# A change to a kernel

A Trainium2 kernel in raw Bass for eight cores. Each change is traced through the code before it is run; then its result is given, and at the end why.

## The inputs

From the reference program:

~~~python
kernel_name = 'mk_recurrent_d1_jaxref_r8_4ffe1e'
~~~

The reference program's inputs, by name, type and shape, before any split over the cores:

~~~text
L0_attn_hidden_states: float32 [1, 1024, 512]
L0_attn_q_a_w: float32 [512, 192]
L0_attn_q_a_norm_w: float32 [192]
L0_attn_q_b_w: float32 [192, 6144]
L0_attn_kv_a_w: float32 [512, 128]
L0_attn_kv_a_norm_w: float32 [64]
L0_attn_kv_b_w: float32 [64, 8192]
L0_attn_o_w: float32 [4096, 512]
L0_attn_idx_wq_w: float32 [512, 2048]
L0_attn_idx_wk_w: float32 [512, 128]
L0_attn_idx_weights_w: float32 [512, 16]
L0_ffn_W_base: float32 [512, 512]
L0_ffn_b_base: float32 [512]
L0_ffn_W_router: float32 [8, 512]
L0_ffn_lora_A: float32 [8, 16, 512]
L0_ffn_lora_B: float32 [8, 512, 16]
~~~

## The kernel

This version passes the check below. Parts that the changes do not touch are left out, as marked.

~~~python
from contextlib import ExitStack
import concourse.bass as bass
from concourse import mybir
F32 = mybir.dt.float32
F32R = mybir.dt.float32r
F16 = mybir.dt.float16
BF16 = mybir.dt.bfloat16
I32 = mybir.dt.int32
U32 = mybir.dt.uint32
ALU = mybir.AluOpType
ACT = mybir.ActivationFunctionType
AX = mybir.AxisListType.X
NCORES = 8
P = 128
S, HID = 1024, 512
NT = S // P
HC = HID // P
H, NOPE, ROPE, VD = 32, 128, 64, 128
QR, KVR = 192, 64
Q2 = QR - P
IH, ID, TOPK = 16, 128, 128
E, R = 8, 16
EPS = 1e-5
ROWS = S // NCORES
NQ, RB = 8, ROWS // 8
ORDER = [0, 7, 1, 6, 2, 5, 3, 4]
HALF = ROWS // 2
NHP = IH // 2
NGRP, GH = 4, 8
NB, BH = 4, 8
BP = BH // 2
TILES = NGRP * NQ
CIW, CRT, CLO = QR, QR + IH, QR + IH + E
NOWN = CLO + E * R
SCALE = float(NOPE + ROPE) ** -0.5
IW_SCALE = float(IH) ** -0.5 * float(ID) ** -0.5
LORA_SCALE = 2.0
FUTURE = -3.0e38
TAKEN = -3.4e38
BAR = -3.2e38
MASKED = -1.0e30
ROUNDS = TOPK // 8
SWAP = [i ^ 1 for i in range(32)]
NBUF = 4
SRING = 6
def extent(b):
    return P * (b + 1)
def block_of(i):
    return ORDER[i % NQ]
def mask_at(b):
    return sum(extent(k) for k in range(b))
def chunks_of(b):
    n = b + 1
    return [(0, n)] if n <= 4 else [(0, (n + 1) // 2), ((n + 1) // 2, n // 2)]
CHUNKS = [(i, b0, nb) for i in range(TILES) for b0, nb in chunks_of(block_of(i))]
FIRST_CHUNK = [min(n for n, c in enumerate(CHUNKS) if c[0] == i) for i in range(TILES)]
LAST_CHUNK = [max(n for n, c in enumerate(CHUNKS) if c[0] == i) for i in range(TILES)]
MASK_PIECES = [(b, lo, min(lo + 512, extent(b))) for b in ORDER for lo in range(0, extent(b), 512)]
MASK_DONE = {b: max(m for m, piece in enumerate(MASK_PIECES) if piece[0] == b) + 1 for b in ORDER}
LATE_BATCHES = (2, 3)
NPAIR = H // 2
ROPE_AFTER = 10
EARLY_PAIRS = 14
def attention_plan():
    chunks = [[n for n, c in enumerate(CHUNKS) if c[0] == i] for i in range(TILES)]
    fill_at = {}
    for k, b in enumerate(LATE_BATCHES):
        for at, what in ((0, "pe"), (2, "c"), (3, "ph")):
            fill_at.setdefault(at + 4 * k, []).append((what, b))
    for k, pair in enumerate(range(EARLY_PAIRS, NPAIR)):
        fill_at.setdefault(5 + 3 * k, []).append(("vo", pair))
    for g in range(NGRP):
        work = [("ot", g)] + [("f", g, j) for j in range(GH // 2) if g < NGRP - 1]
        for at, w in zip((0, 1, 3, 5, 7), work):
            fill_at.setdefault(NQ * (g + 1) + 1 + at, []).append(w)
    def scores(i):
        masks = [("m", m) for m, piece in enumerate(MASK_PIECES) if piece[0] == ORDER[i]] if i < NQ else []
        return [("s", i)] + masks
    plan = [w for k in (0, 1) for i in (0, 1) for w in scores(i) if (w[0] == "m") == k] + fill_at.pop(0)
    for i in range(TILES + 1):
        fill = fill_at.pop(i, [])
        if i < TILES:
            plan += [("t", n) for n in chunks[i]]
        plan += fill[:1]
        if i + 2 < TILES:
            plan += scores(i + 2)
        if i:
            plan += [("av", n) for n in chunks[i - 1]]
        plan += fill[1:]
    for at in sorted(fill_at):
        plan += fill_at[at]
    return plan
PLAN = attention_plan()
RING = ("m", "t", "ot", "vo")
RING_USES = [w for w in PLAN if w[0] in RING]
def build(nc, A):
    with ExitStack() as ctx:
        def sb(name, shape, dt=F32):
            return ctx.enter_context(nc.sbuf_tensor(name, shape, dt))
        def sem(name):
            return ctx.enter_context(nc.semaphore(name))
        ps = ctx.enter_context(nc.psum_tensor("ps", [P, 8, 512], F32))
        xown = sb("xown", [P, HID])
        xoT = sb("xoT", [P, HC, P])
        wearly = sb("wearly", [P, HC * NOWN + 2 * HC * P])
        wown = wearly[:, 0:HC * NOWN].rearrange("p (c n) -> p c n", c=HC)
        ikw = wearly[:, HC * NOWN:HC * (NOWN + P)].rearrange("p (c n) -> p c n", c=HC)
        kvw = wearly[:, HC * (NOWN + P):].rearrange("p (c n) -> p c n", c=HC)
        xreg = sb("xreg", [P, NT * HID])
        treg = sb("treg", [P, HC * S])
        ireg = sb("ireg", [P, HC * IH * ID])
        hreg = sb("hreg", [P, 2, BH * 256])
        pairw = sb("pairw", [P, 2, 2, BP * P])
        Wc = sb("Wc", [P, 2, 2, BP * P])
        Kh = [sb(f"K{k}h", [P, S], F32R) for k in "TF"]
        Kl = [sb(f"K{k}l", [P, S], F32R) for k in "TF"]
        Vhl = sb("Vhl", [P, NT, 2, KVR], F16)
        Qh = sb("Qh", [P, H * P], F32R)
        Ql = sb("Ql", [P, H * P], F32R)
        qT = sb("qT", [P, 2, P])
        acc = sb("acc", [P, S])
        Sm = sb("Sm", [P, 2, S])
        maskb = sb("maskb", [P, S], BF16)
        ident = sb("ident", [P, P])
        Sel = sb("Sel", [P, NQ, P], BF16)
        pj = sb("pj", [P, NOWN])
        qn = sb("qn", [P, QR])
        hwsb = sb("hwsb", [P, E * R])
        hwT = sb("hwT", [P, P])
        ropeC = sb("ropeC", [P, P])
        ropeS = sb("ropeS", [P, P])
        OT = pairw[:, 0, :, :]
        rowpos = sb("rowpos", [P, 3])
        wkcol = sb("wkcol", [P, 3])
        cf, m1, m2 = (sb(n, [P, BP * P]) for n in ("cf", "m1", "m2"))
        small = sb("small", [P, 304])
        den = sb("den", [P, TILES])
        rden = sb("rden", [P, TILES])
        nmax = sb("nmax", [P, TILES])
        top8 = sb("top8", [P, 8])
        xin = xreg[:, :].rearrange("p (t d) -> p t d", t=NT)
        WbT = xreg[:, 0:HC * HID].rearrange("p (c n) -> p c n", c=HC)
        at = HC * HID
        loraB = xreg[:, at:at + HID]; at += HID
        pjk = xreg[:, at:at + NT * P].rearrange("p (t n) -> p t n", t=NT); at += NT * P
        ktab = xreg[:, at:at + NT * ROPE].rearrange("p (t a n) -> p t a n", t=NT, a=2); at += NT * ROPE
        assert at <= NT * HID
        mrep = xreg[:, 0:mask_at(NQ) // 2].bitcast(BF16)
        assert mask_at(NQ) // 2 <= HC * HID + HID
        xnT = treg[:, :].rearrange("p (c s) -> p c s", c=HC)
        Kf = treg[:, 0:4 * 512].rearrange("p (a n) -> p a n", a=4)
        Pr = [treg[:, S:S + 512], treg[:, 0:S]]
        PTh = treg[:, 2 * S:2 * S + NBUF * 256].bitcast(F16).rearrange("p (a n) -> p a n", a=NBUF)
        PTl = treg[:, 3 * S:3 * S + NBUF * 256].bitcast(F16).rearrange("p (a n) -> p a n", a=NBUF)
        iqw = ireg[:, :].rearrange("p (j c n) -> p j c n", j=4, c=HC)
        Wvo = ireg[:, :].rearrange("p (k n) -> p k n", k=NPAIR)
        VOW = 2 * (HID + KVR)
        vow = [ireg[:, HC * IH * ID - (5 - k) * VOW:HC * IH * ID - (4 - k) * VOW] for k in range(5)]
        vow += [hreg[:, :, :].rearrange("p a n -> p (a n)")[:, k * VOW:(k + 1) * VOW] for k in range(3)]
        vow += [xreg[:, HC * HID + HID:HC * HID + HID + VOW]]
        headw = [hreg[:, k, :].rearrange("p (h n) -> p h n", h=BH) for k in range(2)]
        iqh, iql = Qh[:, 0:IH * P], Ql[:, 0:IH * P]
# ... lines 163 to 169 left out
        Sm2 = [Sm[:, 1, 0:512], Sm[:, 0, :]]
        xnown = Sm[:, 1, 0:HID]
        cmask = sb("cmask", [P, P], BF16)
        On = sb("On", [P, NQ, KVR])
        wqb = sb("wqb", [P, QR])
        bias = wearly[:, 0:HID]
        zbuf = wearly[:, HID:2 * HID]
        ebuf = wearly[:, 2 * HID:3 * HID]
        gate = zbuf
        yout = ebuf
        Qv = [q[:, :].rearrange("p (g b h r) -> p g b h r", g=NGRP, b=NQ, h=GH) for q in (Qh, Ql)]
        (s_xo, s_wown, s_ikw, s_kvw, s_const, s_wkcol, s_bias, s_wb) = map(
            sem, "s_xo s_wown s_ikw s_kvw s_const s_wkcol s_bias s_wb".split())
        s_x = [sem(f"s_x{k}") for k in range(4)]
        s_iqw = [sem(f"s_iqw{k}") for k in range(4)]
        s_pairw = [sem(f"s_pairw{k}") for k in range(2)]
        s_headw = [sem(f"s_headw{k}") for k in range(2)]
        s_vow = [sem(f"s_vow{k}") for k in range(len(vow))]
        s_out = sem("s_out")
        (s_init, s_ident, s_keypos, s_bn, s_mv, s_var, s_sd, s_rs, s_xn, s_xna, s_xt, s_xc, s_pj, s_pjc, s_vec, s_pool,
         s_ik, s_ikh, s_ikl, s_iq, s_iqh, s_iql, s_sc, s_relu, s_acc, s_upper, s_index) = map(sem, (
             "s_init s_ident s_keypos s_bn s_mv s_var s_sd s_rs s_xn s_xna s_xt s_xc s_pj s_pjc s_vec s_pool "
             "s_ik s_ikh s_ikl s_iq s_iqh s_iql s_sc s_relu s_acc s_upper s_index").split())
        (s_sq, s_ms, s_rt, s_qn, s_hw, s_logit, s_ex, s_qt, s_qtc, s_ckv, s_ckvc, s_ksq, s_kms, s_krt, s_krec, s_rk, s_lat, s_lat2, s_krope,
         s_vh, s_v, s_kt, s_kth, s_ktf, s_ktl, s_wc, s_wcc, s_c, s_cf, s_ch, s_cl, s_pe, s_rot, s_rope, s_ph, s_pl,
         s_ffn, s_zc, s_z, s_e, s_e1, s_re, s_top, s_mask, s_mrep, s_mrepc) = map(sem, (
             "s_sq s_ms s_rt s_qn s_hw s_logit s_ex s_qt s_qtc s_ckv s_ckvc s_ksq s_kms s_krt s_krec s_rk s_lat s_lat2 s_krope "
             "s_vh s_v s_kt s_kth s_ktf s_ktl s_wc s_wcc s_c s_cf s_ch s_cl s_pe s_rot s_rope s_ph s_pl "
             "s_ffn s_zc s_z s_e s_e1 s_re s_top s_mask s_mrep s_mrepc").split())
        (s_s, s_masked, s_exp, s_pt, s_hi, s_lo, s_av, s_rden, s_on, s_ott, s_ot, s_vo, s_voc, s_f, s_last, s_y) = map(sem, (
            "s_s s_masked s_exp s_pt s_hi s_lo s_av s_rden s_on s_ott s_ot s_vo s_voc s_f s_last s_y").split())
        s_zero = sem("s_zero")
        block = ctx.enter_context(nc.Block())
        WCB = [(2, 3), (4, 5)]
        CB, PB = (6, 6, 7, 7), (7, 1, 7, 7)
        VOB = [7] + [(7, 0, 1)[p % 3] for p in range(NPAIR - 1)]
        FFNB = 0
        KTB = (2, 3, 4, 5)
        SBANK = [slice(2, 3), slice(0, 2)]
        TBANK, OBANK, FBANK, LASTBANK = (4, 5, 6), 3, 7, (0, 1)
        def places(b, part):
            hs = slice((b % 2) * BP, (b % 2) * BP + BP)
            even = slice(0, 64) if part == 0 else slice(64, P)
            odd = slice(64, P) if part == 0 else slice(0, 64)
            return (even, 2 * (b // 2), hs), (odd, 2 * (b // 2) + 1, hs)
        VOW_AT = (0, 1, 2, 3, 4, 8, 5, 6, 7, 2, 3, 4, 5, 6, 7, 8)
        VOW_LOADS = [VOW_AT[:p].count(at) + 1 for p, at in enumerate(VOW_AT)]
        VOW_FREE = [max((k for k in range(p) if VOW_AT[k] == at), default=None) for p, at in enumerate(VOW_AT)]
        IQB = (5, 6, 0, 1)
        LN_GROUPS = ((0, 1), (1, 5), (5, 9))
        LN_ACT = (3, 4, 7, 8)
        UNITS = [(hp, half, lo) for hp in range(NHP) for half, lo in ((0, 0), (1, 0), (1, 512))]
        @block.sync
        def _(sp):
            sp.dma_start(xown[:, :], A["xown"]).then_inc(s_xo, 16)
            sp.dma_start(wown, A["wown"]).then_inc(s_wown, 16)
            xv = A["x"].rearrange("(t p) d -> p t d", p=P)
            def key_rows(k):
                sp.dma_start(xin[:, 2 * k:2 * k + 2, :], xv[:, 2 * k:2 * k + 2, :]).then_inc(s_x[k], 16)
            def index_weights(j):
                sp.dma_start(iqw[:, j], A["iqw"][j]).then_inc(s_iqw[j], 16)
            key_rows(0)
            key_rows(1)
            index_weights(0)
            key_rows(2)
            sp.dma_start(ikw, A["ikw"]).then_inc(s_ikw, 16)
            key_rows(3)
            for dst, src in ((wqb[:, :], A["wq_norm"].partition_broadcast(P)), (ropeC[:, :], A["ropeC"]), (ropeS[:, :], A["ropeS"]),
                             (rowpos[:, :], A["rowpos"])):
                sp.dma_start(dst, src).then_inc(s_const, 16)
            for j in range(1, 4):
                index_weights(j)
            sp.dma_start(kvw, A["kvw"]).then_inc(s_kvw, 16)
            sp.wait_ge(s_init, 2)
            for half in range(2):
                for col in (half, 2):
                    sp.dma_start(wkcol[half * KVR:(half + 1) * KVR, col:col + 1],
                                 A["wkv_norm"].rearrange("(n a) -> n a", a=1)).then_inc(s_wkcol, 16)
            sp.wait_ge(s_xt, NT + 1)
            sp.dma_start(ktab, A["ktab"]).then_inc(s_wb, 16)
            for b in range(2):
                sp.dma_start(headw[b], A["headw"][b]).then_inc(s_headw[b], 16)
                sp.dma_start(pairw[:, b], A["pairw"][b]).then_inc(s_pairw[b], 16)
            sp.dma_start(WbT, A["WbT"]).then_inc(s_wb, 16)
            sp.dma_start(loraB, A["lora_B"]).then_inc(s_wb, 16)
            sp.wait_ge(s_pj, 1)
            sp.dma_start(bias, A["b_base"].partition_broadcast(P)).then_inc(s_bias, 16)
            def vo_weights(p):
                sp.dma_start(vow[VOW_AT[p]], A["vow"][p]).then_inc(s_vow[VOW_AT[p]], 16)
            sp.wait_ge(s_iq, 4)
            for p in range(5):
                vo_weights(p)
            for b in LATE_BATCHES:
                sp.wait_ge(s_wc, b - 1)
                sp.dma_start(headw[b % 2], A["headw"][b]).then_inc(s_headw[b % 2], 16)
            for b in LATE_BATCHES:
                sp.wait_ge(s_pe, b - 1)
                sp.dma_start(pairw[:, b % 2], A["pairw"][b]).then_inc(s_pairw[b % 2], 16)
            sp.wait_ge(s_lat, NT)
            sp.wait_ge(s_krope, 1)
            vo_weights(5)
            sp.wait_ge(s_wc, NB)
            for p in range(6, 9):
                vo_weights(p)
            for p in range(9, NPAIR):
                sp.wait_ge(s_vo, VOW_FREE[p] + 1)
                vo_weights(p)
            for k in range(2):
                sp.wait_ge(s_y, k + 1)
                sp.dma_start(A["out"][:, k * 256:(k + 1) * 256], yout[:, k * 256:(k + 1) * 256]).then_inc(s_out, 16)
            sp.wait_ge(s_out, 32)
        @block.gpsimd
        def _(pool):
            G = nc.gpsimd
            links = [0]
            def link(ins):
                links[0] += 1
                ins.then_inc(s_pool, 1)
                pool.wait_ge(s_pool, links[0])
            G.memset(ident[:, :], 0.0).then_inc(s_init, 1)
            G.memset(wkcol[:, :], 1.0).then_inc(s_init, 1)
            pool.wait_ge(s_init, 1)
            G.affine_select(out=ident[:, :], in_=ident[:, :], compare_op=ALU.not_equal, fill=1.0,
                            base=0, pattern=[[-1, P]], channel_multiplier=1).then_inc(s_ident, 1)
            G.iota(keypos.bitcast(I32), pattern=[[1, S]], base=0, channel_multiplier=0).then_inc(s_keypos, 1)
            G.iota(small[:, 280:288].bitcast(I32), pattern=[[1, E]], base=0, channel_multiplier=0).then_inc(s_keypos, 1)
            pool.wait_ge(s_ident, 1)
            G.tensor_copy(Sel[:, :, :].rearrange("p b (h r) -> p b h r", h=GH),
                          ident[:, :].rearrange("p (b r) -> p b r", b=NQ).unsqueeze(2).broadcast_to([P, NQ, GH, RB])).then_inc(s_init, 1)
            link(G.memset(acc[0:HALF, 512:S], FUTURE))
            G.memset(qT[Q2:P, 1, :], 0.0).then_inc(s_zero, 1)
            pool.wait_ge(s_zero, 1)
            G.memset(Wc[Q2:P, :, 1, :], 0.0).then_inc(s_zero, 1)
            pool.wait_ge(s_zero, 2)
            def low_queries(b, part, full, s_high, s_low):
                pool.wait_ge(s_high, 2 * b + 2)
                for k, (pp, g, hs) in enumerate(places(b, part)):
                    G.tensor_tensor(Qv[1][pp, g, :, hs, :].rearrange("p b h r -> p h b r"),
                                    full[pp, :].rearrange("p (h b r) -> p h b r", h=BP, b=NQ),
                                    Qv[0][pp, g, :, hs, :].bitcast(F32).rearrange("p b h r -> p h b r"), ALU.subtract).then_inc(s_low, 1)
                    pool.wait_ge(s_low, 2 * b + k + 1)
            def rotate(b):
                m2v = m2[:, :].rearrange("p (h n) -> p h n", h=BP)
                pool.wait_ge(s_rot, 2 * b + 2)
                link(G.tensor_tensor(m2v, m2v, ropeS[:, :].unsqueeze(1).broadcast_to([P, BP, P]), ALU.mult))
                G.tensor_tensor(m1[:, :], m1[:, :], m2[:, :], ALU.add).then_inc(s_rope, 1)
                pool.wait_ge(s_rope, b + 1)
            def queries(b):
                rotate(b)
                low_queries(b, 0, cf, s_ch, s_cl)
                low_queries(b, 1, m1, s_ph, s_pl)
            pool.wait_ge(s_ckvc, 2)
            pool.wait_ge(s_index, 1)
            pool.wait_ge(s_wb, 48)
            kp = pjk[:, :, KVR:P].rearrange("p t (i a) -> p t i a", a=2)
            ro = kbuf[:, :, KVR:P].rearrange("p t (i a) -> p t i a", a=2)
            kt4 = kcross.rearrange("p t (i a) -> p t i a", a=2)
            cos, sin = ktab[:, :, 0, :], ktab[:, :, 1, :]
# ... lines 328 to 330 left out
            link(G.tensor_tensor(kt4[:, :, :, 1], kp[:, :, :, 0], sin, ALU.mult))
            G.tensor_tensor(ro[:, :, :, 0], ro[:, :, :, 0], kt4[:, :, :, 0], ALU.subtract)
            G.tensor_tensor(ro[:, :, :, 1], ro[:, :, :, 1], kt4[:, :, :, 1], ALU.add).then_inc(s_krope, 1)
            pool.wait_ge(s_kms, 1)
            pool.wait_ge(s_krec, 1)
            kms, krec, kr = small[:, 216:224], small[:, 232:240], small[:, 200:208]
            link(G.tensor_tensor(kr, krec, krec, ALU.mult))
            link(G.tensor_tensor(kr, kr, kms, ALU.mult))
            link(G.tensor_scalar(kr, kr, -0.5, 1.5, ALU.mult, ALU.add))
            G.tensor_tensor(kr, kr, krec, ALU.mult).then_inc(s_rk, 1)
            pool.wait_ge(s_vh, 1)
            pool.wait_ge(s_lat, NT)
            G.tensor_tensor(Vhl[:, :, 1, :], kbuf[:, :, 0:KVR], Vhl[:, :, 0, :], ALU.subtract).then_inc(s_v, 1)
            pool.wait_ge(s_v, 1)
            queries(0)
            for k in range(4):
                cols = slice((k % 2) * 512, (k % 2) * 512 + 512)
                pool.wait_ge(s_kth, k + 1)
                pool.wait_ge(s_ktf, k + 1)
                G.tensor_tensor(Kl[k // 2][:, cols], Kf[:, k, :], Kh[k // 2][:, cols].bitcast(F32), ALU.subtract).then_inc(s_ktl, 1)
                pool.wait_ge(s_ktl, k + 1)
            pool.wait_ge(s_zc, 1)
            pool.wait_ge(s_bias, 16)
            G.tensor_tensor(zbuf, zbuf, bias, ALU.add).then_inc(s_z, 1)
            pool.wait_ge(s_z, 1)
            queries(1)
            pool.wait_ge(s_e, 1)
            G.tensor_scalar(ebuf, ebuf, 1.0, None, ALU.add).then_inc(s_e1, 1)
            pool.wait_ge(s_e1, 1)
            for b in LATE_BATCHES:
                queries(b)
        @block.scalar
        def _(act):
            def copy(out, in_):
                return nc.scalar.activation(out, in_, ACT.Copy)
            def deviation(k):
                lo, hi = LN_GROUPS[k]
                act.wait_ge(s_var, k + 1)
                nc.scalar.activation(small[:, 32 + lo:32 + hi], small[:, 20 + lo:20 + hi], ACT.Sqrt).then_inc(s_sd, 1)
            def transposed(t):
                act.wait_ge(s_xt, t + 1)
                src = ps[:, t % 2, :].rearrange("p (c n) -> p c n", c=HC)
                copy(xoT[:, :, :] if t == 0 else xnT[:, :, (t - 1) * P:t * P], src).then_inc(s_xc, 1)
            def normed(t, group):
                act.wait_ge(s_rs, group)
                nc.scalar.activation(xin[:, t - 1, :], xin[:, t - 1, :], ACT.Identity, scale=small[:, 128 + t:129 + t],
                                     bias=small[:, 240 + t:241 + t]).then_inc(s_xna, 1)
            def index_queries(j):
                act.wait_ge(s_iq, j + 1)
                copy(iqh[:, j * 512:(j + 1) * 512], ps[:, IQB[j], :]).then_inc(s_iqh, 1)
# ... lines 381 to 411 left out
            def index_heads(lo, hi):
                for u in range(3 * lo, 3 * hi):
                    act.wait_ge(s_sc, u + 1)
                    b = 2 + u % SRING
                    nc.scalar.activation(ps[:, b, :], ps[:, b, :], ACT.Relu).then_inc(s_relu, 1)
# ... lines 417 to 430 left out
            for t in range(NT):
                nc.scalar.activation(ktmp[:, t, :], pjk[:, t, 0:KVR], ACT.Square, accum_out=small[:, 208 + t:209 + t]).then_inc(s_ksq, 1)
            def products(b):
                act.wait_ge(s_wc, b + 1)
                if b >= 2:
                    act.wait_ge(s_c, b - 1)
                copy(Wc[:, b % 2, 0, :], ps[:, WCB[b % 2][0], :]).then_inc(s_wcc, 1)
                for a in range(2):
                    n = BP // 2 * P
                    copy(Wc[0:Q2, b % 2, 1, a * n:(a + 1) * n], ps[a * Q2:(a + 1) * Q2, WCB[b % 2][1], 0:n]).then_inc(s_wcc, 1)
            def high(b, part, full):
                for pp, g, hs in places(b, part):
                    copy(Qv[0][pp, g, :, hs, :].rearrange("p b h r -> p h b r"),
                         full[pp, :].rearrange("p (h b r) -> p h b r", h=BP, b=NQ)).then_inc(s_ch if part == 0 else s_ph, 1)
            def latent_queries(b):
                act.wait_ge(s_c, b + 1)
                if b:
                    act.wait_ge(s_cl, 2 * b)
                copy(cf[:, :], ps[:, CB[b], :]).then_inc(s_cf, 1)
                act.wait_ge(s_cf, b + 1)
                high(b, 0, cf)
            def rope_queries(b):
                act.wait_ge(s_rope, b + 1)
                high(b, 1, m1)
            def whole_and_high_keys(k):
                cols = slice((k % 2) * 512, (k % 2) * 512 + 512)
                scale = wkcol[:, k // 2:k // 2 + 1]
                act.wait_ge(s_kt, k + 1)
                nc.scalar.activation(Kh[k // 2][:, cols], ps[:, KTB[k], :], ACT.Copy, scale=scale).then_inc(s_kth, 1)
                nc.scalar.activation(Kf[:, k, :], ps[:, KTB[k], :], ACT.Copy, scale=scale).then_inc(s_ktf, 1)
            def vo_products(p, bank):
                act.wait_ge(s_vo, p + 1)
                nc.scalar.activation(Wvo[:, p, :], ps[:, bank, :], ACT.Copy, scale=wkcol[:, 2:3]).then_inc(s_voc, 1)
            products(0)
            products(1)
# ... lines 466 to 469 left out
            for t in range(NT):
                nc.scalar.activation(kbuf[:, t, 0:KVR], pjk[:, t, 0:KVR], ACT.Copy, scale=small[:, 200 + t:201 + t]).then_inc(s_lat, 1)
            act.wait_ge(s_lat, NT)
            copy(kbuf[:, :, P:192], kbuf[:, :, 0:KVR]).then_inc(s_lat2, 1)
            copy(Vhl[:, :, 0, :], kbuf[:, :, 0:KVR]).then_inc(s_vh, 1)
            products(2)
            products(3)
# ... lines 477 to 493 left out
            def exp(i):
                act.wait_ge(s_masked, i + 1)
                if i >= 2:
                    act.wait_ge(s_pt, LAST_CHUNK[i - 2] + 1)
                n = extent(block_of(i))
                nc.scalar.activation(Pr[i % 2][:, 0:n], Sm2[i % 2][:, 0:n], ACT.Exp, bias=nmax[:, i:i + 1], scale=-1.0,
                                     accum_out=den[:, i:i + 1]).then_inc(s_exp, 1)
            act.wait_ge(s_ktl, 4)
            use = 0
            for w in PLAN:
# ... lines 504 to 509 left out
                if w[0] not in RING:
                    continue
                bank = TBANK[use % len(TBANK)]
                use += 1
                if w[0] == "m":
                    b, lo, hi = MASK_PIECES[w[1]]
                    act.wait_ge(s_mrep, w[1] + 1)
                    copy(mrep[:, mask_at(b) + lo:mask_at(b) + hi], ps[:, bank, 0:hi - lo]).then_inc(s_mrepc, 1)
                    continue
                if w[0] == "t":
                    n = w[1]
                    i, b0, nb = CHUNKS[n]
                    act.wait_ge(s_pt, n + 1)
                    if n >= NBUF:
                        act.wait_ge(s_av, n - NBUF + 1)
                    copy(PTh[:, n % NBUF, 0:nb * P], ps[:, bank, 0:nb * P]).then_inc(s_hi, 1)
                    if n == LAST_CHUNK[i] and i + 1 < TILES:
                        exp(i + 1)
                elif w[0] == "ot":
                    g = w[1]
                    act.wait_ge(s_ott, g + 1)
                    if g >= 2:
                        act.wait_ge(s_f, GH // 2 * (g - 1))
                    src = ps[:, bank, :].rearrange("p (b h r) -> p b h r", b=NQ // 2, h=GH)
                    dst = OT[:, g % 2].rearrange("p (h b r) -> p b h r", h=GH // 2, b=NQ)
                    for odd in range(2 if g < NGRP - 1 else 1):
                        for k in range(2):
                            copy(dst[k * KVR:(k + 1) * KVR, odd::2], src[odd * KVR:(odd + 1) * KVR, :, k * 4:k * 4 + 4]).then_inc(s_ot, 1)
                else:
                    vo_products(w[1], bank)
        @block.vector
        def _(dve):
            V = nc.vector
            links = [0]
            def link(ins):
                links[0] += 1
                ins.then_inc(s_vec, 1)
                dve.wait_ge(s_vec, links[0])
            def rsqrt_refine(out, x, root, t):
                link(V.reciprocal(t, root))
                link(V.tensor_tensor(out, t, t, ALU.mult))
                link(V.tensor_tensor(out, out, x, ALU.mult))
                link(V.tensor_scalar(out, out, -0.5, 1.5, ALU.mult, ALU.add))
                link(V.tensor_tensor(out, out, t, ALU.mult))
            stats, mv = small[:, 72:126], small[:, 0:18]
            def source(t):
                return xown[:, :] if t == 0 else xin[:, t - 1, :]
            def statistics(lo, hi):
                for t in range(lo, hi):
                    if t == 0:
                        dve.wait_ge(s_xo, 16)
                    else:
                        dve.wait_ge(s_x[(t - 1) // 2], 16)
                    V.bn_stats(stats[:, 6 * t:6 * t + 6], source(t)).then_inc(s_bn, 1)
                for t in range(lo, hi):
                    dve.wait_ge(s_bn, t + 1)
                    V.bn_aggr(mv[:, 2 * t:2 * t + 2], stats[:, 6 * t:6 * t + 6]).then_inc(s_mv, 1)
            def variance(k):
                lo, hi = LN_GROUPS[k]
                dve.wait_ge(s_mv, hi)
                V.tensor_scalar(small[:, 20 + lo:20 + hi], mv.rearrange("p (t a) -> p t a", a=2)[:, lo:hi, 1], EPS, None,
                                ALU.add).then_inc(s_var, 1)
            def deviation(k):
                lo, hi = LN_GROUPS[k]
                dve.wait_ge(s_sd, k + 1)
                dve.wait_ge(s_var, k + 1)
                rsqrt_refine(small[:, 128 + lo:128 + hi], small[:, 20 + lo:20 + hi], small[:, 32 + lo:32 + hi], small[:, 140 + lo:140 + hi])
            def normed(lo, hi):
                for t in range(lo, hi):
                    V.tensor_scalar(xnown if t == 0 else xin[:, t - 1, :], source(t), mv[:, 2 * t:2 * t + 1],
                                    small[:, 128 + t:129 + t], ALU.subtract, ALU.mult).then_inc(s_xn, 1)
            def centre(k):
                lo, hi = LN_GROUPS[k]
                V.scalar_tensor_tensor(small[:, 240 + lo:240 + hi], mv.rearrange("p (t a) -> p t a", a=2)[:, lo:hi, 0], -1.0,
                                       small[:, 128 + lo:128 + hi], ALU.mult, ALU.mult).then_inc(s_rs, 1)
# ... lines 585 to 606 left out
            def index_queries(j):
                cols = slice(j * 512, (j + 1) * 512)
                dve.wait_ge(s_iqh, j + 1)
                V.tensor_tensor(iql[:, cols], ps[:, IQB[j], :], iqh[:, cols].bitcast(F32), ALU.subtract).then_inc(s_iql, 1)
            index_queries(0)
            dve.wait_ge(s_sq, 1)
# ... lines 613 to 621 left out
            link(V.tensor_reduce(small[:, 51:52], lg, AX, ALU.max))
            V.tensor_scalar(small[:, 56:64], lg, small[:, 51:52], None, ALU.subtract).then_inc(s_logit, 1)
            def index_keys(k):
                cols = slice(k * 512, (k + 1) * 512)
                dve.wait_ge(s_ikh, k + 1)
                V.tensor_tensor(ikl[:, cols], ps[:, 3 + k, :], ikh[:, cols].bitcast(F32), ALU.subtract).then_inc(s_ikl, 1)
            index_keys(0)
            dve.wait_ge(s_rt, 1)
# ... lines 630 to 632 left out
            def index_heads(lo, hi):
                for u in range(3 * lo, 3 * hi):
                    hp, half, key = UNITS[u]
                    a = acc2[half][:, key:key + 512]
                    dve.wait_ge(s_relu, u + 1)
                    if u >= 3:
                        dve.wait_ge(s_acc, u - 2)
                    V.scalar_tensor_tensor(a, ps[:, 2 + u % SRING, :], iw[:, half, hp:hp + 1], a, ALU.mult, ALU.add).then_inc(s_acc, 1)
# ... lines 641 to 669 left out
            def rotate(b):
                pe = ps[:, PB[b], :]
                dve.wait_ge(s_pe, b + 1)
                if b:
                    dve.wait_ge(s_pl, 2 * b)
                else:
                    dve.wait_ge(s_krope, 1)
                V.stream_shuffle(m2[:, :], pe, SWAP).then_inc(s_rot, 1)
                V.tensor_tensor(m1[:, :].rearrange("p (h n) -> p h n", h=BP), pe.rearrange("p (h n) -> p h n", h=BP),
                                ropeC[:, :].unsqueeze(1).broadcast_to([P, BP, P]), ALU.mult).then_inc(s_rot, 1)
            for k in range(ROUNDS):
                V.max(top8[:, :], acc[:, :]).then_inc(s_top, 1)
                dve.wait_ge(s_top, 2 * k + 1)
                V.match_replace(acc[:, :], top8[:, :], acc[:, :], TAKEN).then_inc(s_top, 1)
                if k == 3:
                    dve.wait_ge(s_ksq, NT)
                    V.tensor_scalar(small[:, 216:224], small[:, 208:216], 1.0 / KVR, EPS, ALU.mult, ALU.add).then_inc(s_kms, 1)
                if k == 4:
                    dve.wait_ge(s_krt, 1)
# ... lines 689 to 695 left out
            def masked(i):
                b = block_of(i)
                n = extent(b)
                if i < NQ:
                    dve.wait_ge(s_mrepc, MASK_DONE[b])
                dve.wait_ge(s_s, i + 1)
                if i >= 2:
                    dve.wait_ge(s_exp, i - 1)
                src = ps[:, SBANK[i % 2], :].rearrange("p a n -> p (a n)")[:, 0:n]
                V.tensor_tensor_reduce(Sm2[i % 2][:, 0:n], src, mrep[:, mask_at(b):mask_at(b) + n],
                                       -SCALE, 3.0e38, ALU.add, ALU.min, nmax[:, i:i + 1]).then_inc(s_masked, 1)
            def norm(i):
                dve.wait_ge(s_av, LAST_CHUNK[i] + 1)
                V.reciprocal(rden[:, i:i + 1], den[:, i:i + 1]).then_inc(s_rden, 1)
                dve.wait_ge(s_rden, i + 1)
                if i >= NQ:
                    dve.wait_ge(s_ott, i // NQ)
                V.tensor_scalar(On[:, block_of(i), :], ps[:, OBANK, 0:KVR], rden[:, i:i + 1], None,
                                ALU.mult).then_inc(s_on, 1)
            use = 0
            for w in PLAN:
                if w[0] in RING:
                    bank = TBANK[use % len(TBANK)]
                    use += 1
                if w[0] == "pe":
                    rotate(w[1])
                elif w[0] == "s":
                    masked(w[1])
                elif w[0] == "t":
                    n = w[1]
                    i, b0, nb = CHUNKS[n]
                    dve.wait_ge(s_hi, n + 1)
                    V.tensor_tensor(PTl[:, n % NBUF, 0:nb * P], ps[:, bank, 0:nb * P], PTh[:, n % NBUF, 0:nb * P],
                                    ALU.subtract).then_inc(s_lo, 1)
                elif w[0] == "av" and w[1] == LAST_CHUNK[CHUNKS[w[1]][0]]:
                    norm(CHUNKS[w[1]][0])
                elif w[0:2] == ("f", 0):
                    cols = slice(w[2] * P, (w[2] + 1) * P)
                    dve.wait_ge(s_e1, 1)
                    V.reciprocal(ebuf[:, cols], ebuf[:, cols]).then_inc(s_re, 1)
                    dve.wait_ge(s_re, w[2] + 1)
                    link(V.tensor_tensor(gate[:, cols], zbuf[:, cols], ebuf[:, cols], ALU.mult))
            dve.wait_ge(s_ott, NGRP)
            dve.wait_ge(s_f, GH // 2 * (NGRP - 2))
            src = ps[:, bank, :].rearrange("p (b h r) -> p b h r", b=NQ // 2, h=GH)
            dst = OT[:, (NGRP - 1) % 2].rearrange("p (h b r) -> p b h r", h=GH // 2, b=NQ)
            for k in range(2):
                V.tensor_copy(dst[k * KVR:(k + 1) * KVR, 1::2], src[KVR:P, :, k * 4:k * 4 + 4]).then_inc(s_ot, 1)
            dve.wait_ge(s_f, NPAIR - GH // 2)
            link(V.tensor_tensor(yout, ps[:, FBANK, :], gate, ALU.mult))
            link(V.tensor_tensor(yout, yout, xown[:, :], ALU.add))
            for k in range(2):
                cols = slice(k * 256, (k + 1) * 256)
                dve.wait_ge(s_last, k + 1)
                link(V.tensor_tensor(gate[:, cols], ps[:, LASTBANK[k], 0:256], gate[:, cols], ALU.mult))
                V.tensor_tensor(yout[:, cols], yout[:, cols], gate[:, cols], ALU.add).then_inc(s_y, 1)
        @block.tensor
        def _(pe):
            T = nc.tensor
            def mm(out, lhsT, rhs, start=True, stop=True):
                return T.matmul(out, lhsT, rhs, start=start, stop=stop)
            def own_projections():
                pe.wait_ge(s_wown, 16)
                pe.wait_ge(s_xc, 1)
                for c in range(HC):
                    last = mm(ps[:, 2, 0:NOWN], xoT[:, c, :], wown[:, c, :], c == 0, c == HC - 1)
                last.then_inc(s_pj, 1)
            def index_keys(k):
                pe.wait_ge(s_ikw, 16)
                pe.wait_ge(s_xc, 4 * k + 5)
                for c in range(HC):
                    last = mm(ps[:, 3 + k, :], ikw[:, c, :], xnT[:, c, k * 512:(k + 1) * 512], c == 0, c == HC - 1)
                last.then_inc(s_ik, 1)
            def transposes(t):
                if t in LN_ACT:
                    pe.wait_ge(s_xna, LN_ACT.index(t) + 1)
                else:
                    pe.wait_ge(s_xn, sum(k not in LN_ACT for k in range(t + 1)))
                if t >= 2:
                    pe.wait_ge(s_xc, t - 1)
                src = xnown if t == 0 else xin[:, t - 1, :]
                for c in range(HC):
                    last = T.transpose(ps[:, t % 2, c * P:(c + 1) * P], src[:, c * P:(c + 1) * P], ident[:, :])
                last.then_inc(s_xt, 1)
            pe.wait_ge(s_ident, 1)
            def index_queries(j):
                pe.wait_ge(s_iqw[j], 16)
                pe.wait_ge(s_xc, NT + 1 if j >= 2 else 1)
                out = ps[:, IQB[j], :].rearrange("p (n a h r) -> p n h a r", n=2, a=2, h=2)
                for k in range(4):
                    for c in range(HC):
                        last = mm(out[:, k // 2, k % 2], iqw[:, j, c, k * P:(k + 1) * P], xoT[:, c, :], c == 0, c == HC - 1)
                last.then_inc(s_iq, 1)
# ... lines 789 to 798 left out
            def index_heads(lo, hi):
                for u in range(3 * lo, 3 * hi):
                    hp, half, key = UNITS[u]
                    pe.wait_ge(s_iql, max(hp // 2 + 1, 2))
                    pe.wait_ge(s_ikl, 2 if u else 1)
                    if u == 0:
                        pe.wait_ge(s_pjc, 1)
# ... lines 806 to 810 left out
                    mm(out, iql[:, q], ikh[:, keys], False, False)
                    mm(out, iqh[:, q], ikl[:, keys], False, True).then_inc(s_sc, 1)
            index_queries(2)
            index_queries(3)
# ... lines 815 to 831 left out
            def products(b):
# ... lines 833 to 843 left out
                last.then_inc(s_wc, 1)
            def project(bank, w):
                for p in range(BP):
                    cols = slice(p * P, (p + 1) * P)
                    mm(ps[:, bank, cols], w[:, 0, cols], qT[:, 0, :], True, False)
                    last = mm(ps[:, bank, cols], w[:, 1, cols], qT[:, 1, :], False, True)
                return last
            def rope_queries(b):
                pe.wait_ge(s_pairw[b % 2], 16 * (b // 2 + 1))
                if b == 1:
                    pe.wait_ge(s_ckvc, 2)
                elif b == 2:
                    pe.wait_ge(s_voc, EARLY_PAIRS)
                elif b == 3:
                    pe.wait_ge(s_cf, 3)
                project(PB[b], pairw[:, b % 2]).then_inc(s_pe, 1)
            def latent_queries(b):
                pe.wait_ge(s_wcc, 3 * (b + 1))
                if b == 1:
                    pe.wait_ge(s_cf, 1)
                elif b:
                    pe.wait_ge(s_rot, 2 * b + 2)
                project(CB[b], Wc[:, b % 2]).then_inc(s_c, 1)
            def vo_products(p, bank):
                w = vow[VOW_AT[p]]
                pe.wait_ge(s_vow[VOW_AT[p]], 16 * VOW_LOADS[p])
                for k in range(2):
                    last = mm(ps[k * KVR:(k + 1) * KVR, bank, :], w[:, 2 * HID + k * KVR:2 * HID + (k + 1) * KVR], w[:, k * HID:(k + 1) * HID])
                last.then_inc(s_vo, 1)
            def early_vo_products(lo, hi):
                for p in range(lo, hi):
                    if VOB[p] in VOB[:p]:
                        pe.wait_ge(s_voc, max(k for k in range(p) if VOB[k] == VOB[p]) + 1)
                    elif VOB[p] == FFNB:
                        pe.wait_ge(s_zc, 1)
                    else:
                        pe.wait_ge(s_rot, 4 if p else 2)
                    vo_products(p, VOB[p])
            products(0)
# ... lines 883 to 894 left out
            for k in range(4):
                for t in range(4):
                    tile = (k % 2) * 4 + t
                    lo = 0 if k < 2 else KVR
                    last = T.transpose(ps[:, KTB[k], t * P:(t + 1) * P], kbuf[:, tile, lo:lo + P], ident[:, :])
                last.then_inc(s_kt, 1)
            pe.wait_ge(s_wb, 48)
            pe.wait_ge(s_ckvc, 1)
            for c in range(HC):
                mm(ps[:, FFNB, :], xoT[:, c, :], WbT[:, c, :], c == 0, False)
            mm(ps[:, FFNB, :], hwT[:, :], loraB, False, True).then_inc(s_ffn, 1)
            early_vo_products(1, EARLY_PAIRS)
            pe.wait_ge(s_init, 3)
            pe.wait_ge(s_ktf, 4)
            pe.wait_ge(s_zc, 1)
            pe.wait_ge(s_cf, 2)
            pe.wait_ge(s_rot, 4)
            def ring_free(use):
                if use < len(TBANK):
                    return
                w = RING_USES[use - len(TBANK)]
                if w[0] == "m":
                    pe.wait_ge(s_mrepc, w[1] + 1)
                elif w[0] == "t":
                    pe.wait_ge(s_lo, w[1] + 1)
                elif w[0] == "ot":
                    pe.wait_ge(s_ot, 4 * w[1] + 4)
                else:
                    pe.wait_ge(s_voc, w[1] + 1)
            use = 0
            for w in PLAN:
                if w[0] in RING:
                    ring_free(use)
                    bank = TBANK[use % len(TBANK)]
                    use += 1
                if w[0] == "m":
                    b, lo, hi = MASK_PIECES[w[1]]
                    pe.wait_ge(s_mask, 1 if hi <= 512 else 2)
                    mm(ps[:, bank, 0:hi - lo], Sel[:, b, :], maskb[:, lo:hi]).then_inc(s_mrep, 1)
                elif w[0] == "pe":
                    rope_queries(w[1])
                elif w[0] == "c":
                    latent_queries(w[1])
                elif w[0] == "ph":
                    continue
                elif w[0] == "s":
                    i = w[1]
                    if i == 0:
# ... lines 943 to 946 left out
                    if i == 1:
                        pe.wait_ge(s_voc, EARLY_PAIRS)
                    if i == 2 * NQ:
                        pe.wait_ge(s_cl, 2 * NB)
                        pe.wait_ge(s_pl, 2 * NB)
                    if i >= 2:
                        pe.wait_ge(s_masked, i - 1)
                    g, b = i // NQ, block_of(i)
                    n = extent(b)
                    q = slice((g * NQ + b) * P, (g * NQ + b + 1) * P)
                    for lo in range(0, n, 512):
                        hi = min(lo + 512, n)
                        out = ps[:, SBANK[i % 2].start + lo // 512, 0:hi - lo]
                        mm(out, Qh[:, q], Kh[g % 2][:, lo:hi], True, False)
                        mm(out, Ql[:, q], Kh[g % 2][:, lo:hi], False, False)
                        last = mm(out, Qh[:, q], Kl[g % 2][:, lo:hi], False, True)
                    last.then_inc(s_s, 1)
                elif w[0] == "t":
                    n = w[1]
                    i, b0, nb = CHUNKS[n]
                    pe.wait_ge(s_exp, i + 1)
                    for k in range(nb):
                        last = T.transpose(ps[:, bank, k * P:(k + 1) * P], Pr[i % 2][:, (b0 + k) * P:(b0 + k + 1) * P], ident[:, :])
                    last.then_inc(s_pt, 1)
                elif w[0] == "av":
                    n = w[1]
                    i, b0, nb = CHUNKS[n]
                    pe.wait_ge(s_lo, n + 1)
                    if i:
                        pe.wait_ge(s_on, i)
                    out = ps[:, OBANK, 0:KVR]
                    for k in range(nb):
                        first, final = b0 + k == 0, b0 + k == block_of(i)
                        mm(out, PTh[:, n % NBUF, k * P:(k + 1) * P], Vhl[:, b0 + k, 0, :], first, False)
                        mm(out, PTh[:, n % NBUF, k * P:(k + 1) * P], Vhl[:, b0 + k, 1, :], False, False)
                        last = mm(out, PTl[:, n % NBUF, k * P:(k + 1) * P], Vhl[:, b0 + k, 0, :], False, final)
                    last.then_inc(s_av, 1)
                elif w[0] == "ot":
                    g = w[1]
                    pe.wait_ge(s_on, NQ * (g + 1))
                    for k in range(NQ // 2):
                        last = T.transpose(ps[:, bank, k * P:(k + 1) * P], On[:, 2 * k:2 * k + 2, :].rearrange("p b d -> p (b d)"), ident[:, :])
                    last.then_inc(s_ott, 1)
                elif w[0] == "vo":
                    vo_products(w[1], bank)
                else:
                    _, g, j = w
                    pair = g * GH // 2 + j
                    pe.wait_ge(s_voc, pair + 1)
                    pe.wait_ge(s_ot, 4 * g + 4)
                    mm(ps[:, FBANK, :], OT[:, g % 2, j * P:(j + 1) * P], Wvo[:, pair, :], pair == 0, pair == NPAIR - GH // 2 - 1).then_inc(s_f, 1)
            pe.wait_ge(s_ot, 4 * NGRP)
            pe.wait_ge(s_masked, TILES)
            for k in range(2):
                for j in range(GH // 2):
                    last = mm(ps[:, LASTBANK[k], 0:256], OT[:, (NGRP - 1) % 2, j * P:(j + 1) * P],
                              Wvo[:, NPAIR - GH // 2 + j, k * 256:(k + 1) * 256], j == 0, j == GH // 2 - 1)
                last.then_inc(s_last, 1)
def kernel(**inputs):
    import numpy as np
    import concourse.bacc as bacc
    from concourse.bass_utils import run_bass_kernel_spmd as run
    f = {k.replace("L0_", ""): np.asarray(v) for k, v in inputs.items()}
    x = f["attn_hidden_states"].reshape(S, HID)
    qb = f["attn_q_b_w"].reshape(QR, H, NOPE + ROPE)
    kvb = f["attn_kv_b_w"].reshape(KVR, H, NOPE + VD)
    def by_chunk(w):
        return w.reshape(HC, P, -1).transpose(1, 0, 2)
    headw = np.concatenate([qb[:, :, :NOPE].transpose(2, 1, 0), kvb[:, :, :NOPE].transpose(2, 1, 0)], axis=2)
    headw = headw.reshape(P, NB, BH, QR + KVR).transpose(1, 0, 2, 3)
    qpe = qb[:, :, NOPE:].reshape(QR, H // 2, 2, ROPE)[:, :, ::-1].reshape(QR, NB, BP * P).transpose(1, 0, 2)
    pairw = np.zeros((NB, P, 2, BP * P), np.float32)
    pairw[:, :, 0], pairw[:, :Q2, 1] = qpe[:, :P], qpe[:, P:]
    inv = (np.float32(1.0) / np.float32(10000.0) ** (np.arange(0, ROPE, 2, dtype=np.float32) / np.float32(ROPE))).astype(np.float32)
    ang = np.arange(S, dtype=np.float32)[:, None] * inv[None, :]
    cos, sin = np.cos(ang).astype(np.float32), np.sin(ang).astype(np.float32)
    ropeC = np.tile(np.repeat(cos.T, 2, axis=0), (2, 1))
    ropeS = np.tile(np.stack([-sin.T, sin.T], axis=1).reshape(ROPE, S), (2, 1))
    order = [16 * (g // 2) + 2 * k + g % 2 for g in range(NGRP) for k in range(GH)]
    pairs = np.array(order).reshape(NGRP, 2, GH // 2).transpose(0, 2, 1).reshape(NPAIR, 2)
    ow = f["attn_o_w"].reshape(H, VD, HID)[pairs].transpose(0, 2, 1, 3).reshape(NPAIR, VD, 2 * HID)
    kvbv = kvb[:, :, NOPE:].transpose(1, 2, 0)[pairs].transpose(0, 2, 1, 3).reshape(NPAIR, VD, 2 * KVR)
    vow = np.concatenate([ow, kvbv], axis=2)
    shared = {
# ... lines 1031 to 1047 left out
    aps = {name: nc.dram_tensor(f"in_{name}", a.shape, mybir.dt.from_np(a.dtype), kind="ExternalInput").ap()
           for name, a in {**shared, **own[0]}.items()}
    aps["out"] = nc.dram_tensor("out_0", (ROWS, HID), F32, kind="ExternalOutput").ap()
# ... lines 1051 to 1057 left out
~~~

## The check

Each version is built for the chip and then run in the instruction-level simulator with its race detector on. The run must end, and the outputs must be finite and agree with the reference within bounds. A version can fail by a data race, a semaphore race, a deadlock, NaN or inf, wrong values, a read of memory that it has not written, or a refusal by the build. The simulator fills memory that was never written with NaN and refuses most reads of bytes that still belong to an earlier tile.

## Change 1, to the kernel above

~~~diff
--- before.py
+++ after.py
@@ -61,6 +61,8 @@
 NPAIR = H // 2
 ROPE_AFTER = 10
 EARLY_PAIRS = 14
+NWVOH = 6
+SPLIT_PAIRS = NPAIR - GH // 2
 def attention_plan():
     chunks = [[n for n, c in enumerate(CHUNKS) if c[0] == i] for i in range(TILES)]
     fill_at = {}
@@ -108,8 +110,10 @@
         kvw = wearly[:, HC * (NOWN + P):].rearrange("p (c n) -> p c n", c=HC)
         xreg = sb("xreg", [P, NT * HID])
         treg = sb("treg", [P, HC * S])
+        ireg_at = nc.sbuf_base
         ireg = sb("ireg", [P, HC * IH * ID])
         hreg = sb("hreg", [P, 2, BH * 256])
+        pairw_at = nc.sbuf_base
         pairw = sb("pairw", [P, 2, 2, BP * P])
         Wc = sb("Wc", [P, 2, 2, BP * P])
         Kh = [sb(f"K{k}h", [P, S], F32R) for k in "TF"]
@@ -130,11 +134,15 @@
         ropeC = sb("ropeC", [P, P])
         ropeS = sb("ropeS", [P, P])
         OT = pairw[:, 0, :, :]
+        OTh, OTl = (nc.alloc_sbuf_tensor_at(f"OT{n}", [P, 2, BP * P], F32R, offset=pairw_at + k * 2 * BP * P * 4)
+                    for k, n in enumerate("hl"))
+        Wvol = nc.alloc_sbuf_tensor_at("Wvol", [P, NPAIR, HID], F32R, offset=ireg_at)
         rowpos = sb("rowpos", [P, 3])
         wkcol = sb("wkcol", [P, 3])
         cf, m1, m2 = (sb(n, [P, BP * P]) for n in ("cf", "m1", "m2"))
         small = sb("small", [P, 304])
         den = sb("den", [P, TILES])
+        Wvoh = sb("Wvoh", [P, NWVOH, HID], F32R)
         rden = sb("rden", [P, TILES])
         nmax = sb("nmax", [P, TILES])
         top8 = sb("top8", [P, 8])
@@ -199,6 +207,7 @@
         (s_s, s_masked, s_exp, s_pt, s_hi, s_lo, s_av, s_rden, s_on, s_ott, s_ot, s_vo, s_voc, s_f, s_last, s_y) = map(sem, (
             "s_s s_masked s_exp s_pt s_hi s_lo s_av s_rden s_on s_ott s_ot s_vo s_voc s_f s_last s_y").split())
         s_zero = sem("s_zero")
+        (s_otl, s_wvoh, s_wvol) = map(sem, "s_otl s_wvoh s_wvol".split())
         block = ctx.enter_context(nc.Block())
         WCB = [(2, 3), (4, 5)]
         CB, PB = (6, 6, 7, 7), (7, 1, 7, 7)
@@ -357,8 +366,20 @@
             pool.wait_ge(s_e, 1)
             G.tensor_scalar(ebuf, ebuf, 1.0, None, ALU.add).then_inc(s_e1, 1)
             pool.wait_ge(s_e1, 1)
-            for b in LATE_BATCHES:
-                queries(b)
+            def split_output_weights(lo, hi):
+                for p in range(lo, hi):
+                    pool.wait_ge(s_voc, p + 1)
+                    if p >= NWVOH:
+                        pool.wait_ge(s_f, p - NWVOH + 1)
+                    G.tensor_copy(Wvoh[:, p % NWVOH, :], Wvo[:, p, :]).then_inc(s_wvoh, 1)
+                    pool.wait_ge(s_wvoh, p + 1)
+                    G.tensor_tensor(Wvol[:, p, :], Wvo[:, p, :], Wvoh[:, p % NWVOH, :].bitcast(F32),
+                                    ALU.subtract).then_inc(s_wvol, 1)
+                    pool.wait_ge(s_wvol, p + 1)
+            queries(LATE_BATCHES[0])
+            split_output_weights(0, GH // 2)
+            queries(LATE_BATCHES[1])
+            split_output_weights(GH // 2, SPLIT_PAIRS)
         @block.scalar
         def _(act):
             def copy(out, in_):
@@ -531,7 +552,7 @@
                     if g >= 2:
                         act.wait_ge(s_f, GH // 2 * (g - 1))
                     src = ps[:, bank, :].rearrange("p (b h r) -> p b h r", b=NQ // 2, h=GH)
-                    dst = OT[:, g % 2].rearrange("p (h b r) -> p b h r", h=GH // 2, b=NQ)
+                    dst = (OTh if g < NGRP - 1 else OT)[:, g % 2].rearrange("p (h b r) -> p b h r", h=GH // 2, b=NQ)
                     for odd in range(2 if g < NGRP - 1 else 1):
                         for k in range(2):
                             copy(dst[k * KVR:(k + 1) * KVR, odd::2], src[odd * KVR:(odd + 1) * KVR, :, k * 4:k * 4 + 4]).then_inc(s_ot, 1)
@@ -729,6 +750,16 @@
                                     ALU.subtract).then_inc(s_lo, 1)
                 elif w[0] == "av" and w[1] == LAST_CHUNK[CHUNKS[w[1]][0]]:
                     norm(CHUNKS[w[1]][0])
+                elif w[0] == "ot" and w[1] < NGRP - 1:
+                    g = w[1]
+                    src = ps[:, bank, :].rearrange("p (b h r) -> p b h r", b=NQ // 2, h=GH)
+                    low, high = (o[:, g % 2].rearrange("p (h b r) -> p b h r", h=GH // 2, b=NQ) for o in (OTl, OTh))
+                    for odd in range(2):
+                        for k in range(2):
+                            pp, blocks = slice(k * KVR, (k + 1) * KVR), slice(odd, NQ, 2)
+                            dve.wait_ge(s_ot, 4 * g + 2 * odd + k + 1)
+                            V.tensor_tensor(low[pp, blocks], src[odd * KVR:(odd + 1) * KVR, :, k * 4:k * 4 + 4],
+                                            high[pp, blocks].bitcast(F32), ALU.subtract).then_inc(s_otl, 1)
                 elif w[0:2] == ("f", 0):
                     cols = slice(w[2] * P, (w[2] + 1) * P)
                     dve.wait_ge(s_e1, 1)
@@ -918,7 +949,7 @@
                 elif w[0] == "t":
                     pe.wait_ge(s_lo, w[1] + 1)
                 elif w[0] == "ot":
-                    pe.wait_ge(s_ot, 4 * w[1] + 4)
+                    pe.wait_ge(s_otl, 4 * w[1] + 4)
                 else:
                     pe.wait_ge(s_voc, w[1] + 1)
             use = 0
@@ -992,9 +1023,13 @@
                 else:
                     _, g, j = w
                     pair = g * GH // 2 + j
-                    pe.wait_ge(s_voc, pair + 1)
-                    pe.wait_ge(s_ot, 4 * g + 4)
-                    mm(ps[:, FBANK, :], OT[:, g % 2, j * P:(j + 1) * P], Wvo[:, pair, :], pair == 0, pair == NPAIR - GH // 2 - 1).then_inc(s_f, 1)
+                    pe.wait_ge(s_wvol, pair + 1)
+                    pe.wait_ge(s_otl, 4 * g + 4)
+                    oh, ol = (o[:, g % 2, j * P:(j + 1) * P] for o in (OTh, OTl))
+                    wh, wl = Wvoh[:, pair % NWVOH, :], Wvol[:, pair, :]
+                    mm(ps[:, FBANK, :], oh, wh, pair == 0, False)
+                    mm(ps[:, FBANK, :], ol, wh, False, False)
+                    mm(ps[:, FBANK, :], oh, wl, False, pair == SPLIT_PAIRS - 1).then_inc(s_f, 1)
             pe.wait_ge(s_ot, 4 * NGRP)
             pe.wait_ge(s_masked, TILES)
             for k in range(2):
~~~

### Trace

1. Hunks, in order.
 - Constants `NWVOH = 6`, `SPLIT_PAIRS = 16 - 4 = 12`.
 - `ireg_at`, `pairw_at` record `nc.sbuf_base` before `ireg` and `pairw`.
 - `OTh`, `OTl` (F32R, [128,2,512]) lie over `pairw`. `Wvol` (F32R, [128,16,512]) lies over `ireg`.
 - `Wvoh`, a new F32R ring of 6 slots.
 - Semaphores `s_otl`, `s_wvoh`, `s_wvol`.
 - Pool: `split_output_weights` placed around the two late `queries`.
 - ACT: the "ot" copies go to `OTh` for g < 3.
 - DVE: four new subtractions per "ot" with g < 3, reading the TBANK bank.
 - PE: `ring_free` for "ot" waits `s_otl`; "f" becomes three F32R matmuls.

2. Space. `Wvoh` adds 6*512*4 = 12288 bytes. The printed tensors from `xown` to `Vhl` total 130432 bytes. `Qh`/`Ql` bring 163200, `qT` 164224, `acc` 168320, `Sm` 176512, `maskb` 178560, `ident` and `Sel` 181120. `pj`, `qn`, `hwsb`, `hwT` and the rope tables bring 185312, and `rowpos`/`wkcol`, at 32 bytes each, 185376. `cf`, `m1`, `m2` make 191520, `small` 192736, the four short columns 193152, and `cmask`, `On`, `wqb` 196224. With `Wvoh` the total is 208512. The Trainium skill's SBUF page gives about 208 KiB usable. That leaves about 4,300 bytes, less whatever the left-out lines allocate. It fits on the printed lines.

3. Overlay sizes. `pairw` is 2*2*512*4 = 8192 bytes. `OTh` takes bytes 0 to 4095, which is `pairw[:, 0]` and so the old `OT`. `OTl` at +4096 takes `pairw[:, 1]`. `Wvol` is 16*512*4 = 32768 bytes, equal to `ireg`, so `Wvol[:, p]` covers the bytes of `Wvo[:, p]`. These offsets agree provided `nc.sbuf_base` is the next address; the printed lines do not show that attribute.

4. Does `OTl` overwrite pair weights still in use? `pairw[:, 1]` is last read by `rope_queries(3)`, at plan position 4. ot(0) is at position 9 on the same PE queue, whose matmuls complete in order. DVE writes `OTl` only after `s_ot`, which follows `s_ott`. Closed by that chain.

5. Pool split. For p = 0, `wait_ge(s_voc, 1)`, the copy to slot 0, a wait on `s_wvoh` 1, then an in-place subtraction, `s_wvol` 1. For p = 6 it first waits `s_f` 1, so pair 0's first two matmuls have read slot 0. For p = 11 it waits `s_f` 6 before slot 5 is reused. The in-place write needs no other reader of `Wvo[:, p]`: "f" now reads `Wvol`, and the last group reads only pairs 12 to 15. All three operands are in SBUF, so Pool may execute it.

6. Can the `vow` buffers inside `ireg` clash with `Wvol`? `vow[2]` spans columns 4736 to 5887 and is reloaded for p = 9; `vow[3]` spans 5888 to 7039 for p = 10. `Wvol[:, 9]` is written after `s_voc` 10, hence after product 9 consumed the reload. `Wvol[:, 11]` (5632 to 6143) follows `s_voc` 12, hence products 9 and 10 have finished too. For p = 4, columns 2048 to 2559 touch `vow[0]`, used only by product 0. Closed.

7. Deadlock? `split_output_weights(0, 4)` waits only `s_voc` 4, which comes from early products. DVE `rotate(3)` needs `s_pl` 6 and ACT `latent_queries(3)` needs `s_cl` 6, both from `queries(2)`, before the split. PE at tile 16 needs all 16 of `s_cl` and `s_pl`; `queries(3)` precedes any `s_f` wait. f(pair) needs `s_wvol` pair+1, and `s_wvol` p+1 needs f(p-6). No cycle.

8. `s_ot` and `s_otl` counts. ACT raises `s_ot` to 4, 8, 12 for g = 0, 1, 2; DVE waits 4g+1 to 4g+4. `s_otl` reaches 12. `ring_free` for ot(2) would need 12; ot(3) is the last ring use, so 16 is never requested. For g = 2 ACT waits `s_f` 4 before overwriting `OTh[:, 0]`, and DVE inherits that through `s_ot`. For g = 3 both writers wait `s_f` 8, so the readers of `OTh[:, 1]` are done.

9. Operand shapes on DVE. For odd = 0, k = 1, `src` is partitions 0 to 63 of PSUM, `high` and `low` are partitions 64 to 127 of SBUF, each [64,4,4,16]. There is one PSUM input and one SBUF input, so neither the one-PSUM-input limit nor the rule on two SBUF inputs is met. PE has both operands F32R. No refusal is seen here.

10. The "ot" bank during the new subtractions. ACT issues, for g = 0, four copies with no wait between them: (odd 0, k 0), (odd 0, k 1), (odd 1, k 0), (odd 1, k 1). Each ends `.then_inc(s_ot, 1)` and reads `src[odd * KVR:(odd + 1) * KVR, :, k * 4:k * 4 + 4]`. DVE's first subtraction waits `dve.wait_ge(s_ot, 4 * g + 2 * odd + k + 1)`, which is 1. It then reads partitions 0 to 63 of the bank. What orders it against ACT's second copy? That copy also reads partitions 0 to 63 of the same bank, at other columns. DVE has waited only for copy 1, and ACT waits for nothing from DVE before copy 2.

11. Is read against read harmless? The Trainium skill's PSUM page says no: two engines on one bank and 32-partition quadrant at once raise a collision, ScalarE read with VectorE read included, even at disjoint columns, and the readers can get wrong data. Copy 2 and subtraction 1 share quadrants 0 and 1. Copy 4 and subtraction 3 share quadrants 2 and 3 in the same way.

12. Would timing keep them apart? ACT copy 2 is already queued behind copy 1, and DVE is released by copy 1's completion. The two may run together whenever DVE has reached its wait; no semaphore prevents it. Other printed shared banks are ordered: "t" has DVE wait `s_hi` after ACT's only copy, and `index_queries` waits `s_iqh`. In the last group ACT takes partitions 0 to 63 and DVE 64 to 127, different quadrants. The new hunk lacks both protections.

13. Weighing. Overlays, ring, counts and deadlock close on printed lines. Space fits by about 4,300 bytes, with some left-out lines unknown. The fault met first is the unordered ACT and DVE access to one PSUM bank and quadrant in ot(0), repeated for g = 1 and 2. The forecast is a PSUM bank conflict reported as a race; the remaining doubt is whether the simulator counts two reads.

Verdict before the run: it fails with a data race (chance of passing: 24 in 100).

### Result

The version failed with a data race.

~~~text
PsumBankConflict: PSUM bank conflict (core 0): DVE READ(ps) and the earlier Activation READ(ps) both use PSUM bank 6, partitions 0-31, and nothing orders them: the earlier instruction is Activation instruction #175 and engine DVE is only synchronized with Activation instructions through #174.
Prior Instruction I-657 : ACT Activation out=[dt.float32r@OTh_49_set+65536:[[1024, 64], [32, 4], [128, 4], [1, 16]]] in=[dt.float32@ps_set+3136:[[4096, 64], [128, 4], [1, 64]], 0, 1, 0] func=ActivationFunctionType.Copy  update:S[s_ot]++1
Current Instruction I-1271 : DVE TensorTensor wait:S[s_ot]>=1 out=[dt.float32r@OTl_50_set:[[1024, 64], [32, 4], [128, 4], [1, 16]]] in=[dt.float32@ps_set+3072:[[4096, 64], [128, 4], [1, 64]], dt.float32@OTh_49_set:[[1024, 64], [32, 4], [128, 4], [1, 16]]] op=AluOpType.subtract  update:S[s_otl]++1
~~~

## Trying a fix

Step 10 found it: I-657 is ACT's second copy (#175, offset 3136), I-1271 the first subtraction (offset 3072), whose `s_ot` wait of 1 covers only #174. Waiting for `4 * g + 4` puts every subtraction after all four copies; the last group already uses separate quadrants.

~~~diff
--- before.py
+++ after.py
@@ -758,5 +758,5 @@
                         for k in range(2):
                             pp, blocks = slice(k * KVR, (k + 1) * KVR), slice(odd, NQ, 2)
-                            dve.wait_ge(s_ot, 4 * g + 2 * odd + k + 1)
+                            dve.wait_ge(s_ot, 4 * g + 4)
                             V.tensor_tensor(low[pp, blocks], src[odd * KVR:(odd + 1) * KVR, :, k * 4:k * 4 + 4],
                                             high[pp, blocks].bitcast(F32), ALU.subtract).then_inc(s_otl, 1)
~~~

Each DVE subtraction now follows all four ACT copies of its group, and `ring_free` holds the bank until `s_otl` counts the subtractions. The four copies need nothing from those subtractions, so no cycle arises, and `s_ot` reaches 4, 8 and 12 in turn. No space is added. The remaining risk is a fault hidden behind this one, in the aliased `Wvol` and `OTl` or in left-out lines; the printed orderings all close. Chance of passing: 88 in 100.

The patched version passed the check.

The pass confirms that waiting for `4 * g + 4` cures the fault without deadlock; the patched version was not run on a chip. It adds more order than needed: the first two subtractions also wait for copies 3 and 4, which read partitions 64 to 127, so that overlap is given up, while every part of the change stays. By the printed lines a wait for `4 * g + 2 * odd + 2` would order the same pairs of reads and keep that overlap.

## Why change 1 failed

The deciding rule is on the Trainium skill's PSUM page: two engines need ordering per bank and 32-partition quadrant, even when both only read. Before the change DVE read no `ot` bank for g < 3, and for g = 3 it takes the quadrants that ACT leaves. By that page a run on the chip would be at risk: such reads, where they overlap, can return wrong data and raise an error.

The trace in hindsight. Steps 10 and 11 decided it, and their cause is right.

Step 7's "all 16 of `s_cl` and `s_pl`" holds only as a sum: the waits are `2 * NB` = 8 on each, and each batch adds 2.

The space total in step 2 recounts to 208512, but left-out lines could add to it, and step 3 rested on the unseen `nc.sbuf_base`, so step 13 goes too far where it says that the overlays close on printed lines. The patched version's pass shows that the tensors fit, that the overlays work as placed and that no deadlock arises.

The failing run settles the doubt in step 13: the checker does count two reads. Step 12's claim that copy 2 is already queued was an assumption and was not needed.

To carry over. When a change makes a second engine access a PSUM bank that another engine reads or writes in several pieces, check that every piece in the same bank and quadrants is ordered before or after the new access, not just the piece whose data it needs.
